# A change to a kernel

A Trainium2 kernel in raw Bass. Each change is traced through the code before it is run; then its result is given, and at the end why.

## The inputs

The reference program's inputs, by name, type and shape:

~~~text
x: float32 [16, 256, 256]
ctx_1024: float32 [16, 256, 256]
mask_Bx1x1xS2_ik0: int32 [16, 1, 1, 256]
L0_xattn_Wq: float32 [256, 256]
L0_xattn_bq: float32 [256]
L0_xattn_Wk: float32 [256, 256]
L0_xattn_bk: float32 [256]
L0_xattn_Wv: float32 [256, 256]
L0_xattn_bv: float32 [256]
L0_xattn_Wo: float32 [256, 256]
L0_xattn_bo: float32 [256]
L0_ffn_wg: float32 [256, 8]
L0_ffn_W: float32 [8, 256, 256]
L0_ffn_b: float32 [8, 256]
~~~

## The kernel

This version passes the check below. Parts that the changes do not touch are left out, as marked.

~~~python
from contextlib import ExitStack
import concourse.bass as bass
from concourse import mybir
P = 128
ALU = mybir.AluOpType
ACT = mybir.ActivationFunctionType
AX = mybir.AxisListType
F32 = mybir.dt.float32
BF16 = mybir.dt.bfloat16
I32 = mybir.dt.int32
U32 = mybir.dt.uint32
RING = 3
EPS = 1e-5
NEG = -1e9
FAR = 1e6
PAIRS = [(0, 0), (0, 1), (1, 0), (0, 2), (2, 0), (1, 1)]
def xattn_moe(nc, x, ctx_in, mask, wq, bq, wk, bk, wv, bv, wo, bo, wg, w_exp, b_exp, out):
    B, S, D = x.shape
    E = wg.shape[1]
    T = B * S
    CAP = T // E
    H = 16
    DEP = D // H
    KC = D // P
    TC = S // P
    HH = H // 2
    QUADS = 2 * H // 4
    TERM = len(PAIRS) * DEP
    MROW = TERM
    XROW = TERM + 3
    KROWS = XROW + 3
    SCALE = float(DEP) ** -0.5
# ... lines 33 to 38 stand in the diff
    m_v = mask.rearrange("b o u (c p) -> b (o u p) c", p=P)
    out_v = out.rearrange("b (c p) d -> b p c d", p=P)
    out_rows = out.rearrange("b s d -> (b s) d")
    split_d = nc.dram_tensor("split_d", (RING, 2, 3, H * DEP, S), BF16, kind="Internal").ap()
    maskp_d = nc.dram_tensor("maskp_d", (B, 3, S), BF16, kind="Internal").ap()
    negmax_d = nc.dram_tensor("negmax_d", (RING, 6, H, S), BF16, kind="Internal").ap()
    slots_d = nc.dram_tensor("slots_d", (T, ROW), F32, kind="Internal").ap()
    with ExitStack() as es:
        def sb(name, shape, dt=F32):
            return es.enter_context(nc.sbuf_tensor(name, shape, dt))
        def sem(name):
            return es.enter_context(nc.semaphore(name))
        w_sb = {n: sb(f"w{n}", [P, KC, D]) for n in "qkvo"}
        wg_sb = sb("wg_sb", [P, KC, E])
        bias_qk = sb("bias_qk", [P, 2, KC])
        bv_sb = sb("bv_sb", [P, D])
        bo_sb = sb("bo_sb", [P, D])
        ident = sb("ident", [P, P])
        tri = sb("tri", [P, P], BF16)
# ... lines 58 to 66 stand in the diff
        x_sb = sb("x_sb", [P, RING, TC, D])
        c_sb = sb("c_sb", [P, RING, TC, D])
        st1 = sb("st1", [P, TC, 6])
# ... lines 70 to 74 left out
        qk = sb("qk", [P, 2, KC, S])
        parts = sb("parts", [P, 2, 3, KC, S], BF16)
        qs = sb("qs", [P, RING, H, S], BF16)
        ks = sb("ks", [P, RING, H, S], BF16)
# ... lines 79 to 84 stand in the diff
        probs = sb("probs", [P, 4, 2 * S])
        av = sb("av", [P, 2, 2, S])
        rec = sb("rec", [P, 2, TC, HH])
# ... lines 88 to 105 left out
        loc = sb("loc", [P, TC, E])
        locv = sb("locv", [P, TC])
        slotf = sb("slotf", [P, TC])
# ... lines 109 to 126 stand in the diff
        x_landed = [sem(f"x_landed{s}") for s in range(RING)]
        c_landed = [sem(f"c_landed{s}") for s in range(RING)]
        mc_landed = [sem(f"mc_landed{s}") for s in range(RING)]
        xr_landed = [sem(f"xr_landed{s}") for s in range(RING)]
        split_out = [sem(f"split_out{s}") for s in range(RING)]
        stack_landed = [sem(f"stack_landed{s}") for s in range(RING)]
        nm_out = [sem(f"nm_out{h}") for h in range(2)]
# ... lines 134 to 141 stand in the diff
        TASKS = ["MTb", "CT", "C2T", "XT", "NT", "K", "O", "Q", "MTa", "V", "X2T", "C1T", "R", "L"]
        made = {t: sem(f"made_{t}") for t in TASKS}
        took = {t: sem(f"took_{t}") for t in TASKS}
# ... lines 145 to 151 stand in the diff
        p2_ready = sem("p2_ready")
        exp_done = sem("exp_done")
        pv_done = sem("pv_done")
        av_ready = [sem("av_ready0"), sem("av_ready1")]
        mbias_ready = sem("mbias_ready")
# ... lines 157 to 159 left out
        rs2_chain = sem("rs2_chain")
# ... lines 161 to 165 left out
        we_T = sem("we_T")
        weT_ready = sem("weT_ready")
        gn_ready = sem("gn_ready")
        gT_made = sem("gT_made")
        gT_ready = sem("gT_ready")
        y_made = sem("y_made")
        y_chain = sem("y_chain")
        gtok_ready = sem("gtok_ready")
        ROUTE1, ROUTE2 = 11, 6
        ROUTE = ROUTE1 + ROUTE2
# ... lines 176 to 183 stand in the diff
            return True if known is None else 0 <= known + stage < B
        def wait(eng, s, value):
            if isinstance(value, int) and value <= 0:
                return
            eng.wait_ge(s, value)
        def apart(eng):
            eng.sem_inc(passed, 1)
        def claim(pe, task, i, known):
            order = [t for t in TASKS if bank_of(t) is bank_of(task)]
            n = order.index(task)
            back = 0
            while True:
                n -= 1
                if n < 0:
                    n, back = len(order) - 1, back + 1
# ... lines 199 to 204 stand in the diff
        def slot_of(slot, stage):
            return (slot + stage) % RING
        block = es.enter_context(nc.Block())
        def looped(eng, turn):
            for i in range(-3, FULL[0]):
                turn(i, i, i % RING, lambda st, i=i: (i + st) // RING + 1)
            with eng.Fori(0, len(FULL) // RING) as j:
                for u in range(RING):
                    c = u + FULL[0]
                    turn(j * RING + c, None, c % RING, lambda st, c=c: j + ((c + st) // RING + 1))
            for i in range(FULL[-1] + 1, B + 1):
# ... lines 216 to 243 stand in the diff
                    sp.dma_start(x_sb[:, s], x_v[i + 3]).then_inc(x_landed[s], 16)
                    wait(sp, made["CT"], i + 1)
                    apart(sp)
# ... lines 247 to 260 stand in the diff
                    apart(sp)
                    wait(sp, p2_ready, H * i)
                    apart(sp)
                    for side, stack in ((0, qs), (1, ks)):
                        src = split_d[s, side].rearrange("r (h d) t -> r d h t", d=DEP)
                        for n, pair in enumerate(PAIRS):
                            sp.dma_start(stack[n * DEP:(n + 1) * DEP, s], src[pair[side]]).then_inc(stack_landed[s], 16)
# ... lines 268 to 292 stand in the diff
                    apart(sp)
                    sp.dma_start(out_v[i - 1], rows[:, s, :, 0:D]).then_inc(store_out[s], 16)
# ... lines 295 to 325 stand in the diff
            pool.wait_ge(pool_const, 4)
            g.affine_select(out=ident[:, :], in_=ident[:, :], compare_op=ALU.not_equal, fill=1.0,
                            base=0, pattern=[[-1, P]], channel_multiplier=1).then_inc(pool_const, 1)
            g.affine_select(out=tri[:, :], in_=tri[:, :], compare_op=ALU.is_gt, fill=0.0,
                            base=0, pattern=[[1, P]], channel_multiplier=-1).then_inc(pool_const, 1)
            g.iota(iota8[:, :, :], pattern=[[0, TC], [1, E]], base=0, channel_multiplier=0,
                   allow_small_or_imprecise_dtypes=True).then_inc(pool_const, 1)
            g.iota(tokf[:, :], pattern=[[P, TC]], base=-S, channel_multiplier=1,
                   allow_small_or_imprecise_dtypes=True).then_inc(pool_const, 1)
# ... lines 335 to 354 stand in the diff
                    g.tensor_scalar(rs1[:, 0], mv1[:, :, 1], EPS, None, ALU.add).then_inc(rs1_chain, 1)
                    pool.wait_ge(rs1_chain, 2 * (i + 3) + 1)
                    apart(pool)
                    g.tensor_tensor(rs1[:, 1], rs1[:, 0], expo[:, :], ALU.pow).then_inc(rs1_chain, 1)
                if has(0, i, known):
# ... lines 360 to 368 stand in the diff
                                    ALU.add).then_inc(xr_ready, 1)
                    pool.wait_ge(ln2_chain, 4 * i)
                    apart(pool)
                    g.tensor_scalar(rs2[:, :], mv2[:, :, 1], EPS, None, ALU.add).then_inc(rs2_chain, 1)
                    pool.wait_ge(rs2_chain, 3 * (i - 1) + 1)
                    apart(pool)
# ... lines 375 to 440 stand in the diff
                        if k == 0:
                            act.wait_ge(mbias_ready, i + 1)
                        c = k % 2
# ... lines 444 to 455 left out
                    if k == 2 and has(3, i, known):
                        evac("XT", i + 3, xnT[:, :, :].rearrange("p c t -> p (c t)"))
                    if k == 2 and has(-1, i, known):
# ... lines 459 to 493 stand in the diff
            dve.wait_ge(mask_landed, 16)
            v.tensor_scalar(mask_f[:, :], mask_i[:, :], NEG / SCALE, None, ALU.mult).then_inc(dve_const, 1)
            dve.wait_ge(dve_const, 3)
            v.tensor_copy(mask_p[:, 0], mask_f[:, :]).then_inc(dve_const, 1)
# ... lines 498 to 502 left out
            v.tensor_tensor(mask_p[:, 2], mask_f[:, :], mask_p[:, 1], ALU.subtract).then_inc(dve_const, 1)
            dve.wait_ge(pool_const, 8)
            def normalise(task, half, b):
                src = bank_of(task)[:, :].rearrange("p (q h e) -> p q h e", q=TC, e=32)
# ... lines 507 to 517 stand in the diff
                for t in range(TC):
                    dve.wait_ge(chain, 4 * b + t + 1)
                    apart(dve)
                    v.bn_aggr(mv[:, t], st[:, t]).then_inc(chain, 1)
            def turn(i, known, slot, rnd):
                sp1 = slot_of(slot, -1)
                for k in range(QUADS):
                    if has(1, i, known):
                        for h in (2 * k, 2 * k + 1):
# ... lines 527 to 529 left out
                            if h == HH:
                                wait(dve, made["MTb"], i + 1)
                            v.tensor_reduce(mx[:, h], P1[h % 2][:, :].rearrange("p (q t) -> p q t", q=TC),
# ... lines 533 to 546 stand in the diff
                        dve.wait_ge(rs1_chain, 2 * (i + 4))
                        wait(dve, made["XT"], i + 3)
                        for t in range(TC):
                            r = v.tensor_scalar(xn[:, t], x_sb[:, slot_of(slot, 3), t], mv1[:, t, 0:1],
                                                rs1[:, 1, t:t + 1], ALU.subtract, ALU.mult)
                        r.then_inc(xn_ready, 1)
# ... lines 553 to 569 stand in the diff
                        r.then_inc(x2n_ready, 1)
                    if k == 5 and has(1, i, known):
# ... lines 572 to 579 stand in the diff
                                        ALU.add).then_inc(took["V"], 1)
                    if k == 5 and has(0, i, known):
                        normalise("C1T", 0, i)
                    if k == 6 and has(-1, i, known):
# ... lines 584 to 591 left out
                        v.tensor_copy(lg[:, :, :], bank_of("R")[:, 0:TC * E].rearrange("p (q e) -> p q e", e=E)
                                      ).then_inc(took["R"], 1)
                        dve.wait_ge(took["R"], i)
# ... lines 595 to 601 stand in the diff
                        for t in range(TC):
                            step(v.max_index(topi[:, t], top[:, t], lg[:, t]))
# ... lines 604 to 614 left out
                    if k == 7 and has(-1, i, known):
# ... lines 616 to 625 left out
                        v.tensor_tensor(loc[:, :, :], bank_of("L")[:, 0:TC * E].rearrange("p (q e) -> p q e", e=E),
                                        oh[:, :, :], ALU.mult).then_inc(took["L"], 1)
# ... lines 628 to 637 left out
                        step(v.tensor_tensor(slotf[:, :], slotf[:, :], late[:, :], ALU.add))
                        steps_done()
# ... lines 640 to 678 stand in the diff
            pe.wait_ge(pool_const, 8)
            pe.wait_ge(dve_const, 7)
# ... lines 681 to 705 left out
            def negmax(task, half, b, i, known):
                pe.wait_ge(max_done, H * b + HH * (half + 1))
                claim(pe, task, i, known)
                for q in range(TC):
                    r = t_.transpose(bank_of(task)[0:HH, q * P:(q + 1) * P], mx[:, half * HH:(half + 1) * HH, q], ident[:, :])
# ... lines 711 to 719 stand in the diff
                        if k == 0:
                            pe.wait_ge(nm_landed[0][slot], 16 * rnd(0))
# ... lines 722 to 799 left out
                    if k == 7 and has(-1, i, known):
                        pe.wait_ge(route, ROUTE * (i - 1) + ROUTE1)
                        claim(pe, "L", i, known)
                        o = bank_of("L")[:, 0:TC * E]
# ... lines 804 to 846 stand in the diff
    import numpy as _np
    import concourse.bacc as _bacc
# ... lines 849 to 861 left out
~~~

## The check

Each version is built for the chip and then run in the instruction-level simulator with its race detector on. The run must end, and the outputs must be finite and agree with the reference within bounds. A version can fail by a data race, a semaphore race, a deadlock, NaN or inf, wrong values, a read of memory that it has not written, or a refusal by the build. The simulator fills memory that was never written with NaN and refuses most reads of bytes that still belong to an earlier tile.

## Change 1, to the kernel above

~~~diff
--- before.py
+++ after.py
@@ -33,6 +33,9 @@
     ROW = D + 4
     MEAN, RSTD, GATE, TOK = D, D + 1, D + 2, D + 3
     GT = CAP // P
+    FARR = 4
+    FARS = T // (FARR * P)
+    GR = 6
     assert S == 256 and D == 256 and KC == 2 and TC == 2 and KROWS <= P
     x_v = x.rearrange("b (c p) d -> b p c d", p=P)
     c_v = ctx_in.rearrange("b (c p) d -> b p c d", p=P)
@@ -58,9 +61,7 @@
         onesm = sb("onesm", [P, P], BF16)
         expo = sb("expo", [P, TC])
         iota8 = sb("iota8", [P, TC, E])
-        far = sb("far", [P, 8 * ROW])
         ones_row = sb("ones_row", [3, H * S], BF16)
-        zero_row = sb("zero_row", [3, H * S], BF16)
         mask_i = sb("mask_i", [B, S], I32)
         mask_f = sb("mask_f", [B, S])
         mask_p = sb("mask_p", [B, 3, S], BF16)
@@ -79,6 +80,7 @@
         v_sb = sb("v_sb", [P, RING, TC, H, 32])
         mx = sb("mx", [P, H, TC])
         nm = sb("nm", [HH, 2, S])
+        zeros = sb("zeros", [P, KC * S])
         nmp = sb("nmp", [HH, 2, 3, S], BF16)
         mask_c = sb("mask_c", [P, RING, TC], I32)
         mbias = sb("mbias", [P, RING, TC])
@@ -109,18 +111,25 @@
         late = sb("late", [P, TC])
         tokf = sb("tokf", [P, TC])
         sloti = sb("sloti", [P, RING, TC], U32)
-        g_rows = sb("g_rows", [P, 2, GT, ROW])
-        w_in = sb("w_in", [P, 2, KC, D])
-        be_sb = sb("be_sb", [P, 2, D])
-        weT = sb("weT", [P, 2, KC, D])
-        g_n = sb("g_n", [P, GT, D])
-        g_T = sb("g_T", [P, 2, KC, S])
+        g_rows = sb("g_rows", [P, GR, GT, ROW])
+        g_flat = g_rows[:, :, :, :].rearrange("p e g r -> p (e g r)")
+        w_in = g_flat[:, 0:E * KC * D].rearrange("p (e c h) -> p e c h", e=E, c=KC)
+        far = g_flat[:, E * KC * D:E * KC * D + FARR * ROW]
+        zero_row = probs[0:3].rearrange("p s t -> p (s t)").bitcast(BF16)
+        be_sb = sb("be_sb", [P, E, D])
+        weT = sb("weT", [P, E, KC, D])
+        spare = [ks[:, s].rearrange("p h t -> p (h t)").bitcast(F32) for s in range(RING)]
+        g_n = spare[0].rearrange("p (s g n) -> p s g n", s=2, g=GT)
+        g_T = spare[1].rearrange("p (s r c t) -> p s r c t", s=2, r=2, c=KC)
+        g_out = spare[2].rearrange("p (s g n) -> p s g n", s=2, g=GT)
         g_y = sb("g_y", [P, 2, D])
-        g_out = sb("g_out", [P, 2, GT, D])
-        g_tok = sb("g_tok", [P, 2, GT], U32)
+        g_tok = sb("g_tok", [P, E, GT], U32)
         bank = [es.enter_context(nc.psum_tensor(f"bank{n}", [P, 512], F32)) for n in range(8)]
         P1, P2, CB, M = bank[0:2], bank[2:5], bank[5], bank[6:8]
+        wqk_landed = sem("wqk_landed")
         w_landed = sem("w_landed")
+        we_landed = sem("we_landed")
+        far_out = sem("far_out")
         mask_landed = sem("mask_landed")
         maskp_out = sem("maskp_out")
         const_out = sem("const_out")
@@ -134,8 +143,7 @@
         nm_landed = [[sem(f"nm_landed{h}_{s}") for s in range(RING)] for h in range(2)]
         store_out = [sem(f"store_out{s}") for s in range(RING)]
         scat_out = [sem(f"scat_out{s}") for s in range(RING)]
-        g_landed = [sem(f"g_landed{s}") for s in range(2)]
-        we_landed = [sem(f"we_landed{s}") for s in range(2)]
+        g_landed = [sem(f"g_landed{e}") for e in range(E)]
         y_out = [sem(f"y_out{s}") for s in range(2)]
         pool_const = sem("pool_const")
         dve_const = sem("dve_const")
@@ -145,7 +153,10 @@
         ln1_chain = sem("ln1_chain")
         rs1_chain = sem("rs1_chain")
         xn_ready = sem("xn_ready")
-        split_chain = sem("split_chain")
+        high_done = {t: sem(f"high_done_{t}") for t in "QK"}
+        mid_done = {t: sem(f"mid_done_{t}") for t in "QK"}
+        split_done = sem("split_done")
+        nm_high = [sem("nm_high0"), sem("nm_high1")]
         p1_ready = sem("p1_ready")
         max_done = sem("max_done")
         nm_chain = [sem("nm_chain0"), sem("nm_chain1")]
@@ -176,8 +187,11 @@
         STACK_DMAS = 2 * len(PAIRS) + 2
         STAGE = {"XT": 3, "CT": 3, "K": 3, "Q": 3, "V": 1, "MTa": 1, "MTb": 0, "C1T": 0,
                  "C2T": -1, "NT": -1, "O": -1, "X2T": -1, "R": -1, "L": -1}
+        WTURN = {-3: range(0, E // 2), -2: range(E // 2, E)}
         FULL = range(1, B - 3)
         assert len(FULL) % RING == 0
+        def g_bank(e, r):
+            return ((P2[0], P2[1]), (P2[2], CB))[e % 2][r]
         def bank_of(task):
             return M[TASKS.index(task) % 2]
         def has(stage, i, known):
@@ -199,6 +213,8 @@
                 if known is not None and known - back < -3:
                     return
                 t = order[n]
+                if known is None and back and STAGE[t] < 0:
+                    return
                 if has(STAGE[t], i, None if known is None else known - back):
                     wait(pe, took[t], i - back + STAGE[t] + 1)
                     return
@@ -216,28 +232,27 @@
                 turn(i, i, i % RING, lambda st, i=i: (i + st) // RING + 1)
         @block.sync
         def _(sp):
-            for n, w in zip("qkvo", (wq, wk, wv, wo)):
-                sp.dma_start(w_sb[n][:, :, :], w.rearrange("(c p) n -> p c n", p=P)).then_inc(w_landed, 16)
-            sp.dma_start(wg_sb[:, :, :], wg.rearrange("(c p) e -> p c e", p=P)).then_inc(w_landed, 16)
-            for n, v in enumerate((bq, bk)):
-                sp.dma_start(bias_qk[:, n, :], v.rearrange("(c p) -> p c", p=P),
-                             allow_slow_non_contiguous=True).then_inc(w_landed, 16)
-            for t, v in ((bv_sb, bv), (bo_sb, bo)):
-                sp.dma_start(t[:, :], v.rearrange("(o n) -> o n", o=1).to_broadcast([P, D])).then_inc(w_landed, 16)
-            sp.dma_start(mask_i[:, :], mask.rearrange("b o u s -> (b o u) s")).then_inc(mask_landed, 16)
-            sp.wait_ge(pool_const, 1)
-            far_v = slots_d.rearrange("(n p r) c -> n p (r c)", p=P, r=8)
-            for n in range(T // (8 * P)):
-                sp.dma_start(far_v[n], far[:, :]).then_inc(const_out, 16)
+            for b in range(RING):
+                sp.dma_start(x_sb[:, b], x_v[b]).then_inc(x_landed[b], 16)
+                sp.dma_start(c_sb[:, b], c_v[b]).then_inc(c_landed[b], 16)
             sp.wait_ge(dve_const, 2)
             for s in range(RING):
-                sp.dma_start(negmax_d[s, 0:3].rearrange("r h t -> r (h t)"), zero_row[:, :]).then_inc(const_out, 16)
+                sp.dma_start(negmax_d[s, 0:3].rearrange("r h t -> r (h t)"), zero_row).then_inc(const_out, 16)
                 sp.dma_start(ks[XROW:KROWS, s].rearrange("r h t -> r (h t)"), ones_row[:, :]).then_inc(const_out, 16)
             sp.wait_ge(dve_const, 7)
             sp.dma_start(maskp_d, mask_p[:, :, :]).then_inc(maskp_out, 16)
             sp.wait_ge(maskp_out, 16)
+            def negmax_rows(half, b, s, rnd_b):
+                hs = slice(half * HH, (half + 1) * HH)
+                wait(sp, nm_chain[half], 2 * (b + 1))
+                apart(sp)
+                sp.dma_start(negmax_d[s, 3:6, hs].rearrange("r h t -> h r t"), nmp[:, half]).then_inc(nm_out[half], 16)
+                wait(sp, nm_out[half], 16 * (b + 1))
+                apart(sp)
+                sp.dma_start(qs[MROW:KROWS, s, hs].rearrange("r h t -> r (h t)"),
+                             negmax_d[s, :, hs].rearrange("r h t -> r (h t)")).then_inc(nm_landed[half][s], 16)
             def turn(i, known, slot, rnd):
-                if has(3, i, known):
+                if has(3, i, known) and not (known is not None and known + 3 < RING):
                     s = slot_of(slot, 3)
                     wait(sp, xn_ready, i + 1)
                     apart(sp)
@@ -247,14 +262,24 @@
                     sp.dma_start(c_sb[:, s], c_v[i + 3]).then_inc(c_landed[s], 16)
                 if has(-1, i, known):
                     s = slot_of(slot, -1)
-                    wait(sp, took["O"], i - 1)
+                    wait(sp, max_done, H * i)
                     apart(sp)
                     sp.dma_start(xr[:, s], x_v[i - 1]).then_inc(xr_landed[s], 16)
                 if has(1, i, known):
                     s = slot_of(slot, 1)
-                    wait(sp, mbias_ready, i - 1)
+                    wait(sp, max_done, H * i)
                     apart(sp)
                     sp.dma_start(mask_c[:, s], m_v[i + 1], allow_slow_non_contiguous=True).then_inc(mc_landed[s], 16)
+                if has(2, i, known):
+                    s = slot_of(slot, 2)
+                    wait(sp, split_done, 2 * (i + 3))
+                    apart(sp)
+                    wait(sp, stack_landed[s], 16 * STACK_DMAS * (rnd(2) - 1))
+                    apart(sp)
+                    sp.dma_start(split_d[s].rearrange("e r (c p) t -> p (e r c) t", p=P),
+                                 parts[:, :, :, :, :].rearrange("p e r c t -> p (e r c) t")).then_inc(split_out[s], 16)
+                if has(0, i, known):
+                    negmax_rows(1, i, slot, rnd(0))
                 if has(2, i, known):
                     s = slot_of(slot, 2)
                     wait(sp, split_out[s], 16 * rnd(2))
@@ -268,25 +293,8 @@
                     sp.dma_start(qs[MROW:MROW + 3, s].rearrange("r h t -> r (h t)"), ones_row[:, :]).then_inc(stack_landed[s], 16)
                     sp.dma_start(ks[MROW:MROW + 3, s], maskp_d[i + 2].rearrange("r (o t) -> r o t", o=1).to_broadcast([3, H, S])
                                  ).then_inc(stack_landed[s], 16)
-                for half, stage in ((1, 0), (0, 1)):
-                    if has(stage, i, known):
-                        s = slot_of(slot, stage)
-                        hs = slice(half * HH, (half + 1) * HH)
-                        wait(sp, nm_chain[half], 4 * (i + stage + 1))
-                        apart(sp)
-                        sp.dma_start(negmax_d[s, 3:6, hs].rearrange("r h t -> h r t"), nmp[:, half]).then_inc(nm_out[half], 16)
-                        wait(sp, nm_out[half], 16 * (i + stage + 1))
-                        apart(sp)
-                        sp.dma_start(qs[MROW:KROWS, s, hs].rearrange("r h t -> r (h t)"),
-                                     negmax_d[s, :, hs].rearrange("r h t -> r (h t)")).then_inc(nm_landed[half][s], 16)
-                if has(3, i, known):
-                    s = slot_of(slot, 3)
-                    wait(sp, split_chain, 4 * (i + 4))
-                    apart(sp)
-                    wait(sp, stack_landed[s], 16 * STACK_DMAS * (rnd(3) - 1) if known is None or rnd(3) > 1 else 0)
-                    apart(sp)
-                    sp.dma_start(split_d[s].rearrange("e r (c p) t -> p (e r c) t", p=P),
-                                 parts[:, :, :, :, :].rearrange("p e r c t -> p (e r c) t")).then_inc(split_out[s], 16)
+                if has(1, i, known):
+                    negmax_rows(0, i + 1, slot_of(slot, 1), rnd(1))
                 if has(-1, i, known):
                     s = slot_of(slot, -1)
                     wait(sp, took["O"], i)
@@ -295,31 +303,20 @@
             looped(sp, turn)
             for s in range(RING):
                 n = len(range(s, B, RING))
-                sp.wait_ge(store_out[s], 16 * n)
-                sp.wait_ge(scat_out[s], 32 * n)
-            sp.wait_ge(const_out, 16 * (T // (8 * P) + 2 * RING))
+                sp.wait_ge(scat_out[s], 32 * (n + 1))
             slots_v = slots_d.rearrange("(e g p) c -> e p g c", e=E, p=P)
-            def load(e, s, waited):
-                if waited:
-                    wait(sp, y_chain, 4 * (e - 1))
-                    apart(sp)
-                    wait(sp, we_T, e - 1)
-                    apart(sp)
-                sp.dma_start(g_rows[:, s], slots_v[e]).then_inc(g_landed[s], 16)
-                sp.dma_start(w_in[:, s], w_exp[e].rearrange("(c p) h -> p c h", p=P)).then_inc(we_landed[s], 16)
-                sp.dma_start(be_sb[:, s], b_exp[e:e + 1, :].to_broadcast([P, D]) if isinstance(e, int) else
-                             b_exp[bass.ds(e, 1), :].to_broadcast([P, D])).then_inc(we_landed[s], 16)
-            for e in range(2):
-                load(e, e, False)
-            with sp.Fori(1, E // 2) as j:
-                for s in range(2):
-                    load(j * 2 + s, s, True)
+            for e in range(E):
+                if e >= GR:
+                    sp.wait_ge(y_chain, 4 * (e - GR + 1))
+                sp.dma_start(g_rows[:, e % GR], slots_v[e]).then_inc(g_landed[e], 16)
             for s in range(2):
                 sp.wait_ge(y_out[s], 16 * GT * (E // 2))
         @block.gpsimd
         def _(pool):
             g = nc.gpsimd
-            g.memset(far[:, :], FAR).then_inc(pool_const, 1)
+            for s in range(RING):
+                pool.sem_inc(store_out[s], 16)
+            g.memset(far, FAR).then_inc(pool_const, 1)
             g.memset(expo[:, :], -0.5).then_inc(pool_const, 1)
             g.memset(ident[:, :], 0.0).then_inc(pool_const, 1)
             g.memset(tri[:, :], 1.0).then_inc(pool_const, 1)
@@ -335,20 +332,21 @@
             def negmax_parts(half, b):
                 c = nm_chain[half]
                 pool.wait_ge(took["MTb" if half else "MTa"], b + 1)
-                wait(pool, nm_out[half], 16 * b)
                 apart(pool)
-                g.tensor_copy(nmp[:, half, 0], nm[:, half]).then_inc(c, 1)
-                pool.wait_ge(c, 4 * b + 1)
-                apart(pool)
-                g.tensor_tensor(nm[:, half], nm[:, half], nmp[:, half, 0], ALU.subtract).then_inc(c, 1)
-                pool.wait_ge(c, 4 * b + 2)
-                apart(pool)
-                g.tensor_copy(nmp[:, half, 1], nm[:, half]).then_inc(c, 1)
-                pool.wait_ge(c, 4 * b + 3)
+                g.tensor_tensor(nmp[:, half, 1], nm[:, half], zeros[0:HH, 0:S], ALU.add).then_inc(c, 1)
+                pool.wait_ge(c, 2 * b + 1)
                 apart(pool)
                 g.tensor_tensor(nmp[:, half, 2], nm[:, half], nmp[:, half, 1], ALU.subtract).then_inc(c, 1)
+            def low_part(task, b):
+                side = 1 if task == "K" else 0
+                pool.wait_ge(mid_done[task], b + 1)
+                apart(pool)
+                g.tensor_tensor(parts[:, side, 2], qk[:, side], parts[:, side, 1], ALU.subtract).then_inc(split_done, 1)
             def turn(i, known, slot, rnd):
-                s3 = slot_of(slot, 3)
+                if known == -1:
+                    far_v = slots_d.rearrange("(n p r) c -> n p (r c)", p=P, r=FARR)
+                    for n in range(FARS):
+                        g.dma_start(far_v[n], far).then_inc(scat_out[n // 2] if n < 2 * RING else far_out, 16)
                 if has(3, i, known):
                     pool.wait_ge(ln1_chain, 4 * (i + 4))
                     apart(pool)
@@ -360,9 +358,6 @@
                     negmax_parts(1, i)
                 if has(-1, i, known):
                     s = slot_of(slot, -1)
-                    if known is not None and known == 1 or known is None:
-                        pass
-                    pool.wait_ge(w_landed, 16 * 9)
                     pool.wait_ge(xr_landed[s], 16 * rnd(-1))
                     apart(pool)
                     g.tensor_tensor(xr[:, s], xr[:, s], bo_sb[:, :].rearrange("p (o n) -> p o n", o=1).to_broadcast([P, TC, D]),
@@ -375,66 +370,77 @@
                     g.tensor_tensor(rows[:, s, :, RSTD], rs2[:, :], expo[:, :], ALU.pow).then_inc(rs2_chain, 1)
                     g.tensor_copy(rows[:, s, :, MEAN], mv2[:, :, 0]).then_inc(rs2_chain, 1)
                 if has(3, i, known):
-                    pool.wait_ge(took["K"], i + 4)
-                    pool.wait_ge(took["Q"], i + 4)
-                    wait(pool, split_out[slot_of(slot, 2)], 16 * rnd(2) if known is None or known + 2 >= 0 else 0)
-                    apart(pool)
-                    g.tensor_copy(parts[:, :, 0], qk[:, :, :, :]).then_inc(split_chain, 1)
-                    pool.wait_ge(split_chain, 4 * (i + 3) + 1)
-                    apart(pool)
-                    g.tensor_tensor(qk[:, :, :, :], qk[:, :, :, :], parts[:, :, 0], ALU.subtract).then_inc(split_chain, 1)
+                    low_part("K", i + 3)
                 if has(1, i, known):
                     negmax_parts(0, i + 1)
                 if has(3, i, known):
-                    pool.wait_ge(split_chain, 4 * (i + 3) + 2)
-                    apart(pool)
-                    g.tensor_copy(parts[:, :, 1], qk[:, :, :, :]).then_inc(split_chain, 1)
-                    pool.wait_ge(split_chain, 4 * (i + 3) + 3)
-                    apart(pool)
-                    g.tensor_tensor(parts[:, :, 2], qk[:, :, :, :], parts[:, :, 1], ALU.subtract).then_inc(split_chain, 1)
+                    low_part("Q", i + 3)
                 if has(-1, i, known):
                     s = slot_of(slot, -1)
-                    if known is not None:
-                        pool.wait_ge(const_out, 16 * (T // (8 * P) + 2 * RING))
                     pool.wait_ge(rows_ready, i)
                     apart(pool)
                     for t in range(TC):
                         g.indirect_dma_start(slots_d, bass.IndirectOffsetOnAxis(ap=sloti[:, s, t:t + 1], axis=0),
                                              rows[:, s, t, :], None, bounds_check=T - 1, oob_is_err=False
                                              ).then_inc(scat_out[s], 16)
+                if known == 0:
+                    pool.wait_ge(w_landed, 16 * 5)
+                    pool.wait_ge(far_out, 16 * (FARS - 2 * RING))
+                    for n in range(RING):
+                        pool.wait_ge(scat_out[n], 32)
             looped(pool, turn)
-            def finish(e, s):
-                pool.wait_ge(y_chain, 4 * (e + 1))
-                pool.wait_ge(gtok_ready, e + 1)
-                apart(pool)
+            for s in range(RING):
+                pool.wait_ge(store_out[s], 16 * (len(range(s, B, RING)) + 1))
+            for e in range(E):
                 for t in range(GT):
-                    g.indirect_dma_start(out_rows, bass.IndirectOffsetOnAxis(ap=g_tok[:, s, t:t + 1], axis=0),
-                                         g_out[:, s, t, :], None, bounds_check=T - 1, oob_is_err=False
-                                         ).then_inc(y_out[s], 16)
-            with pool.Fori(0, E // 2) as j:
-                for s in range(2):
-                    finish(j * 2 + s, s)
+                    if t % 2 == 0:
+                        pool.wait_ge(y_chain, 4 * e + 2 * (t // 2 + 1))
+                    g.indirect_dma_start(out_rows, bass.IndirectOffsetOnAxis(ap=g_tok[:, e, t:t + 1], axis=0),
+                                         g_out[:, e % 2, t, :], None, bounds_check=T - 1, oob_is_err=False
+                                         ).then_inc(y_out[e % 2], 16)
         @block.scalar
         def _(act):
             a = nc.scalar
             def evac(task, b, dst):
                 act.wait_ge(made[task], b + 1)
                 a.activation(dst, bank_of(task)[:, :], ACT.Copy).then_inc(took[task], 1)
-            def qk_evac(task, side, b):
+            def high_part(task, b, prev_out):
+                side = 1 if task == "K" else 0
                 act.wait_ge(made[task], b + 1)
-                wait(act, split_chain, 4 * b)
+                if prev_out is not None:
+                    wait(act, *prev_out)
                 for c in range(KC):
-                    r = a.activation(qk[:, side, c], bank_of(task)[:, c * S:(c + 1) * S], ACT.Identity,
+                    r = a.activation(parts[:, side, 0, c], bank_of(task)[:, c * S:(c + 1) * S], ACT.Identity,
                                      bias=bias_qk[:, side, c:c + 1])
-                r.then_inc(took[task], 1)
+                r.then_inc(high_done[task], 1)
+            def mid_part(task, b):
+                side = 1 if task == "K" else 0
+                act.wait_ge(took[task], b + 1)
+                a.activation(parts[:, side, 1], qk[:, side], ACT.Copy).then_inc(mid_done[task], 1)
             def neg_evac(task, half, b):
                 act.wait_ge(made[task], b + 1)
-                wait(act, nm_chain[half], 4 * b)
-                a.activation(nm[:, half], bank_of(task)[0:HH, 0:S], ACT.Copy, scale=-1.0).then_inc(took[task], 1)
+                wait(act, nm_out[half], 16 * b)
+                a.activation(nmp[:, half, 0], bank_of(task)[0:HH, 0:S], ACT.Copy, scale=-1.0).then_inc(nm_high[half], 1)
             def sums_evac(half, b, quads):
                 act.wait_ge(pv_done, quads)
-                wait(act, made["C2T" if half else "C1T"], b)
+                wait(act, made["C1T"], b + half)
                 a.activation(av[:, half], CB[:, :].rearrange("p (g t) -> p g t", g=2), ACT.Copy).then_inc(av_ready[half], 1)
+            def weights(e):
+                act.wait_ge(we_T, e + 1)
+                a.activation(weT[:, e].rearrange("p c f -> p (c f)"), CB[:, :] if e % 2 else P2[0][:, :], ACT.Copy).then_inc(weT_ready, 1)
+            for n, w in (("k", wk), ("q", wq)):
+                act.dma_start(w_sb[n][:, :, :], w.rearrange("(c p) n -> p c n", p=P)).then_inc(wqk_landed, 16)
+            for n, v in enumerate((bq, bk)):
+                act.dma_start(bias_qk[:, n, :], v.rearrange("(c p) -> p c", p=P),
+                              allow_slow_non_contiguous=True).then_inc(wqk_landed, 16)
+            act.dma_start(mask_i[:, :], mask.rearrange("b o u s -> (b o u) s")).then_inc(mask_landed, 16)
+            act.dma_start(w_in[:, :, :, :], w_exp.rearrange("e (c p) h -> p e c h", p=P)).then_inc(we_landed, 16)
+            for n, w in (("v", wv), ("o", wo)):
+                act.dma_start(w_sb[n][:, :, :], w.rearrange("(c p) n -> p c n", p=P)).then_inc(w_landed, 16)
+            act.dma_start(wg_sb[:, :, :], wg.rearrange("(c p) e -> p c e", p=P)).then_inc(w_landed, 16)
+            for t, v in ((bv_sb, bv), (bo_sb, bo)):
+                act.dma_start(t[:, :], v.rearrange("(o n) -> o n", o=1).to_broadcast([P, D])).then_inc(w_landed, 16)
+            act.dma_start(be_sb[:, :, :], b_exp.rearrange("(o e) d -> o e d", o=1).to_broadcast([P, E, D])).then_inc(we_landed, 16)
             def turn(i, known, slot, rnd):
                 for k in range(QUADS):
                     if has(0, i, known):
@@ -459,35 +465,40 @@
                         evac("NT", i - 1, anT[:, :, :].rearrange("p c t -> p (c t)"))
                     if k == 3 and has(3, i, known):
                         if known is not None:
-                            act.wait_ge(w_landed, 16 * 9)
-                        qk_evac("K", 1, i + 3)
+                            act.wait_ge(wqk_landed, 16 * 4)
+                        prev = (split_out[slot_of(slot, 2)], 16 * rnd(2)) if known is None or known + 2 >= 0 else None
+                        high_part("K", i + 3, prev)
                     if k == 4 and has(3, i, known):
-                        qk_evac("Q", 0, i + 3)
+                        mid_part("K", i + 3)
+                        high_part("Q", i + 3, None)
                     if k == 4 and has(1, i, known):
                         neg_evac("MTa", 0, i + 1)
                     if k == 4 and has(0, i, known):
                         sums_evac(0, i, QUADS * i + QUADS // 2)
+                    if k == 5 and has(3, i, known):
+                        mid_part("Q", i + 3)
                     if k == 5 and has(-1, i, known):
                         evac("X2T", i - 1, x2T[:, :, :].rearrange("p c t -> p (c t)"))
                     if k == 7 and has(-1, i, known):
                         act.wait_ge(route, ROUTE * (i - 1) + ROUTE1)
                         a.activation(le[:, :, :], ld[:, :, :], ACT.Exp).then_inc(le_ready, 1)
+                if known is not None and known in WTURN:
+                    for e in WTURN[known]:
+                        weights(e)
             looped(act, turn)
-            def expert(e, s):
-                act.wait_ge(we_T, e + 1)
-                a.activation(weT[:, s].rearrange("p c f -> p (c f)"), M[s][:, :], ACT.Copy).then_inc(weT_ready, 1)
+            for e in range(E):
                 for r in range(2):
                     act.wait_ge(gT_made, 2 * e + r + 1)
-                    a.activation(g_T[:, r].rearrange("p c t -> p (c t)"), P1[r][:, :], ACT.Copy).then_inc(gT_ready, 1)
-            with act.Fori(0, E // 2) as j:
-                for s in range(2):
-                    expert(j * 2 + s, s)
+                    if e >= 2:
+                        act.wait_ge(y_made, 2 * (e - 2) + r + 1)
+                    a.activation(g_T[:, e % 2, r].rearrange("p c t -> p (c t)"), P1[r][:, :], ACT.Copy).then_inc(gT_ready, 1)
         @block.vector
         def _(dve):
             v = nc.vector
             v.memset(ones_row[:, :], 1.0).then_inc(dve_const, 1)
-            v.memset(zero_row[:, :], 0.0).then_inc(dve_const, 1)
+            v.memset(zero_row, 0.0).then_inc(dve_const, 1)
             v.memset(onesm[:, :], 1.0)
+            v.memset(zeros[:, :], 0.0)
             v.memset(seen[:, :, :], 0.0)
             for s in range(RING):
                 v.memset(v_sb[:, s], 1.0)
@@ -507,11 +518,26 @@
                 dve.wait_ge(made[task], b + 1)
                 v.reciprocal(rec[:, half], src[:, :, :, DEP]).then_inc(rec_done[half], 1)
                 dve.wait_ge(rec_done[half], b + 1)
-                wait(dve, made["NT"], b)
+                if half == 0:
+                    wait(dve, made["NT"], b)
                 v.tensor_tensor(an[:, :, half * P:(half + 1) * P].rearrange("p q (h d) -> p q h d", d=DEP),
                                 src[:, :, :, 0:DEP],
                                 rec[:, half].rearrange("p q (h o) -> p q h o", o=1).to_broadcast([P, TC, HH, DEP]),
                                 ALU.mult).then_inc(took[task], 1)
+            def rest(task, b):
+                side = 1 if task == "K" else 0
+                dve.wait_ge(high_done[task], b + 1)
+                wait(dve, split_done, 2 * b)
+                for c in range(KC):
+                    r = v.scalar_tensor_tensor(out=qk[:, side, c], in0=bank_of(task)[:, c * S:(c + 1) * S],
+                                               scalar=bias_qk[:, side, c:c + 1], in1=parts[:, side, 0, c],
+                                               op0=ALU.add, op1=ALU.subtract)
+                r.then_inc(took[task], 1)
+            def neg_rest(task, half, b):
+                dve.wait_ge(nm_high[half], b + 1)
+                wait(dve, nm_chain[half], 2 * b)
+                v.scalar_tensor_tensor(out=nm[:, half], in0=bank_of(task)[0:HH, 0:S], scalar=-1.0,
+                                       in1=nmp[:, half, 0], op0=ALU.mult, op1=ALU.subtract).then_inc(took[task], 1)
             def statistics(src, st, mv, chain, b):
                 for t in range(TC):
                     v.bn_stats(st[:, t], src[:, t]).then_inc(chain, 1)
@@ -533,14 +559,14 @@
                                             AX.X, ALU.max).then_inc(max_done, 1)
                     if k == 0 and has(3, i, known):
                         dve.wait_ge(x_landed[slot_of(slot, 3)], 16 * rnd(3))
-                        wait(dve, rs1_chain, 2 * (i + 3))
-                        wait(dve, xn_ready, i + 3)
                         statistics(x_sb[:, slot_of(slot, 3)], st1, mv1, ln1_chain, i + 3)
-                    if k == 0 and has(1, i, known):
+                    if k == 3 and has(1, i, known):
                         s = slot_of(slot, 1)
                         dve.wait_ge(mc_landed[s], 16 * rnd(1))
-                        wait(dve, exp_done, H * (i - 1))
+                        wait(dve, exp_done, H * i)
                         v.tensor_scalar(mbias[:, s], mask_c[:, s], NEG, None, ALU.mult).then_inc(mbias_ready, 1)
+                    if k == 0 and has(0, i, known):
+                        neg_rest("MTb", 1, i)
                     if k == 1 and has(-1, i, known):
                         normalise("C2T", 1, i - 1)
                     if k == 1 and has(3, i, known):
@@ -553,17 +579,21 @@
                     if k == 3 and has(-1, i, known):
                         dve.wait_ge(made["O"], i)
                         dve.wait_ge(xr_ready, i)
-                        if known is None or known >= 4:
-                            dve.wait_ge(store_out[sp1], 16 * (rnd(-1) - 1))
-                            dve.wait_ge(scat_out[sp1], 32 * (rnd(-1) - 1))
+                        dve.wait_ge(store_out[sp1], 16 * rnd(-1))
+                        dve.wait_ge(scat_out[sp1], 32 * rnd(-1))
                         v.tensor_tensor(rows[:, sp1, :, 0:D], bank_of("O")[:, :].rearrange("p (q n) -> p q n", q=TC),
                                         xr[:, sp1], ALU.add).then_inc(took["O"], 1)
                         dve.wait_ge(took["O"], i)
-                        wait(dve, rs2_chain, 3 * (i - 1))
                         statistics(rows[:, sp1, :, 0:D], st2, mv2, ln2_chain, i - 1)
+                    if k == 3 and has(3, i, known):
+                        rest("K", i + 3)
+                    if k == 4 and has(3, i, known):
+                        rest("Q", i + 3)
+                    if k == 4 and has(1, i, known):
+                        neg_rest("MTa", 0, i + 1)
                     if k == 4 and has(-1, i, known):
                         dve.wait_ge(rs2_chain, 3 * i)
-                        wait(dve, made["X2T"], i - 1)
+                        wait(dve, made["C1T"], i)
                         for t in range(TC):
                             r = v.tensor_scalar(x2n[:, t], rows[:, sp1, t, 0:D], rows[:, sp1, t, MEAN:MEAN + 1],
                                                 rows[:, sp1, t, RSTD:RSTD + 1], ALU.subtract, ALU.mult)
@@ -572,8 +602,8 @@
                         s = slot_of(slot, 1)
                         dve.wait_ge(made["V"], i + 2)
                         if known is not None:
-                            dve.wait_ge(w_landed, 16 * 9)
-                        wait(dve, pv_done, QUADS * (i - 1))
+                            dve.wait_ge(w_landed, 16 * 5)
+                        wait(dve, pv_done, QUADS * i)
                         v.tensor_tensor(v_sb[:, s, :, :, 0:DEP],
                                         bank_of("V")[:, :].rearrange("p (c h d) -> p c h d", c=TC, d=DEP),
                                         bv_sb[:, :].rearrange("p (o h d) -> p o h d", o=1, d=DEP).to_broadcast([P, TC, H, DEP]),
@@ -595,7 +625,6 @@
                         apart(dve)
                         for t in range(TC):
                             step(v.max(top[:, t], lg[:, t]))
-                        wait(dve, made["L"], i - 1)
                         step(v.tensor_copy(seen[:, 0], seen[:, TC]))
                         steps_done()
                         apart(dve)
@@ -640,39 +669,34 @@
                         v.tensor_copy(sloti[:, sp1], slotf[:, :]).then_inc(rows_ready, 1)
                         assert n[0] == ROUTE
             looped(dve, turn)
-            def finish(e, s, j):
-                if not isinstance(j, int) or j > 0:
-                    dve.wait_ge(y_out[s], 16 * GT * j)
-                v.tensor_copy(g_tok[:, s], g_rows[:, s, :, TOK]).then_inc(gtok_ready, 1)
-                dve.wait_ge(we_landed[s], 32 * (j + 1))
+            dve.wait_ge(we_landed, 32)
+            def slots_normed(e):
+                dve.wait_ge(g_landed[e], 16)
+                if e >= 2:
+                    dve.wait_ge(gT_made, 2 * (e - 1))
+                for t in range(GT):
+                    v.tensor_scalar(g_n[:, e % 2, t], g_rows[:, e % GR, t, 0:D], g_rows[:, e % GR, t, MEAN:MEAN + 1],
+                                    g_rows[:, e % GR, t, RSTD:RSTD + 1], ALU.subtract, ALU.mult).then_inc(gn_ready, 1)
+            slots_normed(0)
+            for e in range(E):
+                if e + 1 < E:
+                    slots_normed(e + 1)
+                if e >= 2:
+                    dve.wait_ge(y_out[e % 2], 16 * GT * (e // 2))
+                v.tensor_copy(g_tok[:, e], g_rows[:, e % GR, :, TOK])
                 for r in range(2):
                     dve.wait_ge(y_made, 2 * e + r + 1)
-                    v.tensor_tensor(g_y[:, :, :], P2[r][:, :].rearrange("p (q n) -> p q n", q=2),
-                                    be_sb[:, s].rearrange("p (o n) -> p o n", o=1).to_broadcast([P, 2, D]),
+                    if 2 * e + r:
+                        dve.wait_ge(y_chain, 4 * e + 2 * r)
+                    v.tensor_tensor(g_y[:, :, :], g_bank(e, r)[:, :].rearrange("p (q n) -> p q n", q=2),
+                                    be_sb[:, e].rearrange("p (o n) -> p o n", o=1).to_broadcast([P, 2, D]),
                                     ALU.add).then_inc(y_chain, 1)
                     dve.wait_ge(y_chain, 4 * e + 2 * r + 1)
                     for q in range(2):
                         t = 2 * r + q
-                        o = v.scalar_tensor_tensor(out=g_out[:, s, t], in0=g_y[:, q], scalar=g_rows[:, s, t, GATE:GATE + 1],
-                                                   in1=g_rows[:, s, t, 0:D], op0=ALU.mult, op1=ALU.add)
+                        o = v.scalar_tensor_tensor(out=g_out[:, e % 2, t], in0=g_y[:, q], scalar=g_rows[:, e % GR, t, GATE:GATE + 1],
+                                                   in1=g_rows[:, e % GR, t, 0:D], op0=ALU.mult, op1=ALU.add)
                     o.then_inc(y_chain, 1)
-                    if r == 0:
-                        dve.wait_ge(y_chain, 4 * e + 2)
-            def pair(j):
-                for s in range(2):
-                    e = j * 2 + s
-                    dve.wait_ge(g_landed[s], 16 * (j + 1))
-                    wait(dve, gT_made, 2 * e)
-                    if not isinstance(e, int) or e > 0:
-                        dve.wait_ge(y_chain, 4 * e)
-                    for t in range(GT):
-                        r = v.tensor_scalar(g_n[:, t], g_rows[:, s, t, 0:D], g_rows[:, s, t, MEAN:MEAN + 1],
-                                            g_rows[:, s, t, RSTD:RSTD + 1], ALU.subtract, ALU.mult)
-                    r.then_inc(gn_ready, 1)
-                    finish(e, s, j)
-            pair(0)
-            with dve.Fori(1, E // 2) as j:
-                pair(j)
         @block.tensor
         def _(pe):
             t_ = nc.tensor
@@ -711,9 +735,10 @@
                 r.then_inc(made[task], 1)
             def turn(i, known, slot, rnd):
                 if known is not None and known == -3:
-                    pe.wait_ge(w_landed, 16 * 9)
+                    pe.wait_ge(wqk_landed, 16 * 4)
                 if known is not None and known == -1:
-                    pe.wait_ge(const_out, 16 * (T // (8 * P) + 2 * RING))
+                    pe.wait_ge(w_landed, 16 * 5)
+                    pe.wait_ge(const_out, 16 * 2 * RING)
                 for k in range(QUADS):
                     g, c = k // 2, k % 2
                     if has(0, i, known):
@@ -804,43 +829,41 @@
                         t_.matmul(o, tri[:, :], oh[:, :, :].rearrange("p q e -> p (q e)"), start=True, stop=False)
                         t_.matmul(o, onesm[:, :], seen[:, 0:TC, :].rearrange("p q e -> p (q e)"), start=False, stop=True
                                   ).then_inc(made["L"], 1)
+                if known is not None and known in WTURN:
+                    pe.wait_ge(we_landed, 32)
+                    for e in WTURN[known]:
+                        if e >= 2:
+                            pe.wait_ge(weT_ready, e - 1)
+                        for c in range(KC):
+                            for f in range(KC):
+                                r = t_.transpose((CB if e % 2 else P2[0])[:, c * D + f * P:c * D + (f + 1) * P],
+                                                 w_in[:, e, f, c * P:(c + 1) * P], ident[:, :])
+                        r.then_inc(we_T, 1)
             looped(pe, turn)
-            def expert(e, s, j):
-                pe.wait_ge(we_landed[s], 32 * (j + 1))
-                if isinstance(e, int):
-                    pe.wait_ge(took["L"], B)
-                    pe.wait_ge(took["R"], B)
-                if not isinstance(e, int) or e >= 2:
-                    pe.wait_ge(weT_ready, e - 1)
-                    pe.wait_ge(y_made, 2 * (e - 1))
-                for c in range(KC):
-                    for f in range(KC):
-                        r = t_.transpose(M[s][:, c * D + f * P:c * D + (f + 1) * P], w_in[:, s, f, c * P:(c + 1) * P], ident[:, :])
-                r.then_inc(we_T, 1)
-                pe.wait_ge(gn_ready, e + 1)
-                for r2 in range(2):
-                    if not isinstance(e, int) or e > 0:
-                        pe.wait_ge(gT_ready, 2 * e + (r2 - 1))
-                    for c in range(KC):
-                        for q in range(2):
-                            r = t_.transpose(P1[r2][:, c * S + q * P:c * S + (q + 1) * P],
-                                             g_n[:, 2 * r2 + q, c * P:(c + 1) * P], ident[:, :])
-                    r.then_inc(gT_made, 1)
-                pe.wait_ge(weT_ready, e + 1)
-                for r2 in range(2):
-                    pe.wait_ge(gT_ready, 2 * e + (r2 + 1))
-                    if not isinstance(e, int) or e > 0:
-                        pe.wait_ge(y_chain, 4 * e + (2 * r2 - 3))
+            def slots_T(e):
+                for r in range(2):
+                    if e >= 1:
+                        pe.wait_ge(gT_ready, 2 * (e - 1) + r + 1)
+                    for q in range(2):
+                        pe.wait_ge(gn_ready, GT * e + 2 * r + q + 1)
+                        for c in range(KC):
+                            o = t_.transpose(P1[r][:, c * S + q * P:c * S + (q + 1) * P],
+                                             g_n[:, e % 2, 2 * r + q, c * P:(c + 1) * P], ident[:, :])
+                    o.then_inc(gT_made, 1)
+            pe.wait_ge(weT_ready, E)
+            slots_T(0)
+            for e in range(E):
+                if e + 1 < E:
+                    slots_T(e + 1)
+                for r in range(2):
+                    pe.wait_ge(gT_ready, 2 * e + r + 1)
+                    if e >= 2:
+                        pe.wait_ge(y_chain, 4 * (e - 2) + 2 * r + 1)
                     for q in range(2):
                         for c in range(KC):
-                            r = t_.matmul(P2[r2][:, q * D:(q + 1) * D], g_T[:, r2, c, q * P:(q + 1) * P], weT[:, s, c, :],
-                                          start=(c == 0), stop=(c == KC - 1))
-                    r.then_inc(y_made, 1)
-            for s in range(2):
-                expert(s, s, 0)
-            with pe.Fori(1, E // 2) as j:
-                for s in range(2):
-                    expert(j * 2 + s, s, j)
+                            o = t_.matmul(g_bank(e, r)[:, q * D:(q + 1) * D], g_T[:, e % 2, r, c, q * P:(q + 1) * P],
+                                          weT[:, e, c, :], start=(c == 0), stop=(c == KC - 1))
+                    o.then_inc(y_made, 1)
 _INS = ["x", "ctx_1024", "mask_Bx1x1xS2_ik0", "L0_xattn_Wq", "L0_xattn_bq", "L0_xattn_Wk", "L0_xattn_bk",
         "L0_xattn_Wv", "L0_xattn_bv", "L0_xattn_Wo", "L0_xattn_bo", "L0_ffn_wg", "L0_ffn_W", "L0_ffn_b"]
 def kernel(**inputs):
~~~

### Trace

1. Hunks in order.
- Constants: `FARR`, `FARS`, `GR`.
- Buffers: `far`, `zero_row`, `w_in`, `g_n`, `g_T` and `g_out` become views of `g_rows`, `probs` or `ks`. `zeros` is new; `be_sb`, `weT` and `g_tok` grow to E entries.
- Semaphores: `wqk_landed`, `we_landed`, `far_out`, `high_done`, `mid_done`, `split_done`, `nm_high`; one `g_landed` per expert.
- `claim`: drops a wrap-around wait in the rolled loop.
- Sync: early x/c loads, replaced waits, and the split store moved from stage 3 to stage 2.
- Pool: far stores on its own queue, shorter part chains, a `store_out` preset.
- Scalar: weight loads, high and mid parts, `weights`. Vector: `rest`, `neg_rest`, moved mask work.
- Tensor: expert transposes in turns -3 and -2. The expert tail is unrolled on all engines.

2. Sizes. The tail uses four token groups, so GT=4, CAP=512 and T=512E. With E=8, T=4096 and B=16; `FULL` is 1..12, twelve turns, divisible by 3. `g_rows` holds 6·4·260=6240 floats. `w_in` takes 4096 and `far` 1040, ending at 5136. `zero_row` needs 4096 bf16; a `probs` row holds 2048 fp32, the same bytes. Each `ks` slot holds 4096 bf16 = 2048 fp32, exactly 2·4·256 for `g_n` and `g_out` and 2·2·2·256 for `g_T`. The replaced buffers total 51456 bytes and the new ones about 51584, plus 96 for `g_tok`, so growth is small.

3. Are `zero_row` bytes overwritten by exp while the DMAs read them? Tensor waits `const_out` 16·6 at turn -1. Exp needs scores from turn 0, so it comes later.

4. Far stores: FARS=8. n=0..5 give two each to `scat_out[0..2]` (32 each), and n=6,7 give `far_out` 32. Pool waits for both at known 0; the first scatter is in turn 1. Vector waits `32 * rnd(-1)`: batch 0 needs 32, batch 3 needs 64 (far plus batch 0), batch 15 needs 192. Every wait is the total issued so far, so no partial pair can meet it.

5. Can `store_out` be met by different increments? Pool presets 16. The first SP store waits `took["O"]`, and Vector waited for `store_out` 16 before that, so the preset is ordered first. The Trainium skill's DMA rules say a DMA semaphore should be dedicated and 0 at first DMA use; this one is 16. No printed check enforces it, and counts stay multiples of 16. A small doubt stays.

6. Loads. `wqk_landed` gets k, q, bq, bk = 64; `w_landed` gets v, o, wg, bv, bo = 80; `we_landed` gets 32. First uses: K and Q at turn -3 after 64; V at -1 after Tensor's 80; `bo_sb` on Pool at turn 1 after the wait at known 0. Vector's `rest` reads `bias_qk` after `high_done`, whose Scalar producer waited 64.

7. Early transposes. At turn -3, e=0..3 alternate `P2[0]` and `CB`; e≥2 waits `weT_ready` e-1, so e=2 waits for e=0's copy. P2 and CB serve batch 0 only from turn 0. Tensor's tasks in turn -1 depend on Scalar evacuations issued after e=7, so the banks are free.

8. Split chain for batch b=i+3. Scalar writes part 0 after `split_out` of batch i+2. SP issues that store in the same turn i, waiting `split_done` 2(i+3), which Pool reached in turn i-1. Turn -3 has `prev` None; turn -2 waits `split_out[0]` 16, and SP's turn -2 stores batch 0. No cycle. Vector writes `qk` after `high_done` b+1 and `split_done` 2b. Scalar's mid part waits `took`, Pool's low part waits `mid_done`. PSUM is read by Scalar first, then Vector, with a semaphore between. The instruction has one PSUM tensor input and one SBUF input, which is legal.

9. The stage-2 store overwrites `split_d[s]`. For batch 3 it waits 16·14·1 on `stack_landed[0]`, all of batch 0's stack. Closed.

10. Negated maxima. Scalar writes `nmp` part 0 after `nm_out` 16b; Vector writes `nm` after `nm_high` and `nm_chain` 2b. Pool makes parts 1 and 2 with two increments, and SP waits 2(b+1). `zeros` is set on Vector before the `took` that Pool awaits. The same chain covers Pool's dropped `nm_out` wait.

11. Replaced waits.
- `max_done` H·i means Vector finished batch i-1's maxima in turn i-2. It had taken O of batch i-4 in turn i-3, so `xr` is free, and `mask_c` likewise.
- `made["C1T"]` i was signalled in turn i-1 after X2T of batch i-2, so `x2n` is free.
- Second-half sums wait C1T b+1; C2T of b-1 precedes it in the task list and C1T itself needs only half 0. The Trainium skill says matmuls complete in program order.
- `rs1_chain` 2(i+3) was already awaited on Vector in turn i-1 for `xn`; `rs2_chain` likewise.

12. `claim`: MTb wraps to R, CT wraps to L. MTb still waits `max_done` H·i+16. The last maxima of turn i-1 follow Vector's k=6 read of R, so R is closed. L is read at k=7 after those maxima, so this wait does not cover CT. The first maxima of turn i do come after the read of L. If CT follows score matmuls that need a bank freed by those maxima, it is ordered; if it runs at once in k=0 it may not be. The lines placing CT are left out, so this stays open.

13. Deadlock around k=3 and k=4. Vector takes O, then K's rest. Tensor makes K, then O, and claims K only for Q. Vector's Q rest frees V, and V's add frees C1T. Scalar's mid K waits a `took` signalled in Vector's k=3. Pool does rs2 before low K. No loop.

14. Tail. `g_rows` loads wait `scat_out` 32(n+1), which follows every use of `w_in` and `far`. e=6 waits `y_chain` 4 (expert 0 done) and e=7 waits 8. `ks` slots are rewritten after Vector's last turn, which consumed all of attention. `g_n` for e≥2 waits `gT_made` 2(e-1), covering e-2. `g_T` waits `y_made` 2(e-2)+r+1. Result banks wait `y_chain` 4(e-2)+2r+1, the add that read them.

15. Tail cycle? Tensor runs `slots_T(e+1)` before matmul e, and Vector norms e+1 before finishing e. At e=5 this needs `g_landed[6]`, which needs only expert 0 done. At e=7 `g_out` waits `y_out[1]` 16·4·3=192, experts 1, 3 and 5. Pool's waits 4e+2 and 4e+4 cover rows 0-1 and 2-3. `g_tok` is written on Vector before those increments. Pool first waited for all plain stores, so scatters to `out` land later.

16. Weighing. Counts, sizes and aliases close. The riskiest new access that closes is the reuse of `ks` and of `w_in` bytes, closed by the `scat_out` 32(n+1) waits and the end of Vector's turns. What stays open is CT overwriting L's bank without a direct wait, a possible data race, and behind it the preset DMA semaphore. Nothing printed fails for certain, so the forecast is a pass with moderate confidence.

Verdict before the run: it passes the check (chance of passing: 70 in 100).

### Result

The version passed the check.

## Why change 1 passed

A near version failed with a data race:

~~~text
RaceCondition: Single-core race (core 0)
WRITE(slots_d) without proper synchronization with prior op WRITE(slots_d) that updates far_out to 16, but this WRITE only waited on far_out >= 0. Both are SDMA packets (numbered per (queue, engine) ring, over the whole run, in the order their producers registered them): prior is packets on SWDGE queue 0 (qPoolDynamic) engines 0,1,2,3,4,5,6,7,8,9,10,11,12,13,14,15 (#6 on engine 0); current is packet #8 on SWDGE queue 0 (qPoolDynamic) engine 0: same ring (engine 0), but no packet from #6 up to (not including) #8 carries DMB or WB, and a bit on the later packet itself orders nothing before it. R [cut]
[cut]
~~~

From that version to this one:

~~~diff
--- before.py
+++ after.py
@@ -359,6 +359,4 @@
                 if has(-1, i, known):
                     s = slot_of(slot, -1)
-                    if known is not None:
-                        pool.wait_ge(w_landed, 16 * 5)
                     pool.wait_ge(xr_landed[s], 16 * rnd(-1))
                     apart(pool)
@@ -380,8 +378,4 @@
                 if has(-1, i, known):
                     s = slot_of(slot, -1)
-                    if known == 1:
-                        pool.wait_ge(far_out, 16 * (FARS - 2 * RING))
-                        for n in range(RING):
-                            pool.wait_ge(scat_out[n], 32)
                     pool.wait_ge(rows_ready, i)
                     apart(pool)
@@ -390,4 +384,9 @@
                                              rows[:, s, t, :], None, bounds_check=T - 1, oob_is_err=False
                                              ).then_inc(scat_out[s], 16)
+                if known == 0:
+                    pool.wait_ge(w_landed, 16 * 5)
+                    pool.wait_ge(far_out, 16 * (FARS - 2 * RING))
+                    for n in range(RING):
+                        pool.wait_ge(scat_out[n], 32)
             looped(pool, turn)
             for s in range(RING):
~~~

The easiest thing to break was the order between Pool's far stores to `slots_d` and the first token scatter. `looped` passes a real number as `known` only for turns -3 to 0 and for those after `FULL[-1]`. Turn 1, which scatters batch 0, is the first trip of the `Fori` and gets `known` None.

The near version guarded its waits with `if known == 1:`, which is never true, so they were never emitted. This version places them under `if known == 0:`, the last unrolled turn before the loop. There Pool waits `far_out` for 16·(8-6)=32 and each `scat_out[n]` for 32.

The message fits. With FARS=8 the far stores are packets #0 to #7. Packet #6 raises `far_out` to 16. Packet #8, the next one, is likely the first scatter, and it "only waited on far_out >= 0". Both run on the same ring, which gives no order. The message says so, and the Trainium skill's DMA page also says that a shared queue does not order two DMAs and that the completion semaphore must be awaited.

The far stores are issued at known -1, ahead of these waits, so Pool can always pass them. Later turns inherit the order from Pool's instruction stream.

The trace in hindsight. The forecast was right. Step 4 decided it: "Pool waits for both at known 0; the first scatter is in turn 1". It did not spell out that turn 1 is rolled and sees `known` None, but its turn numbers hold, and step 2 had placed `FULL` at 1 to 12.



The E=8 of step 2 is the second dimension of `L0_ffn_wg` in the inputs; packet #8 following the far stores agrees with FARS=8. Step 12 rested on left-out lines for where CT stands; the pass settles that doubt for the simulator only. Step 5's doubt about the `store_out` preset is likewise settled for the checker, while the skill's advice of 0 at first DMA use stands untested on a chip (not run). Step 16 named the `ks` and `w_in` reuse as riskiest rather than the far-store order.

To carry over. When a one-time wait is guarded by a turn number in a partly rolled loop, check that the loop driver really passes that number to an unrolled turn before the first dependent DMA. Sharing a DMA queue with the earlier writes does not replace the wait.
